# A change to a kernel

A Trainium2 kernel in raw Bass. Each change is traced through the code before it is run; then its result is given, and at the end why.

## The inputs

The reference program's inputs, by name, type and shape:

~~~text
r_x_dense: float32 [512, 13]
r_x_sparse: int32 [512, 26]
L0_rec_emb_tables: float32 [26, 12500, 32]
L0_rec_lin_tables: float32 [26, 12500]
L0_rec_W0: float32 [845, 1024]
L0_rec_b0: float32 [1024]
L0_rec_W1: float32 [1024, 512]
L0_rec_b1: float32 [512]
L0_rec_W2: float32 [512, 256]
L0_rec_b2: float32 [256]
L0_rec_Wout: float32 [256, 1]
L0_rec_bout: float32 [1]
~~~

## The kernel

This version passes the check below.

~~~python
from contextlib import ExitStack
import concourse.bass as bass
from concourse import mybir
ALU = mybir.AluOpType
ACT = mybir.ActivationFunctionType
AX = mybir.AxisListType
F32 = mybir.dt.float32
I32 = mybir.dt.int32
U8 = mybir.dt.uint8
P = 128
BLOCK = 32
BANK = 512
QUADS = 6
SLICES = QUADS + 1
TAIL_SLICE = QUADS
ORDER = [TAIL_SLICE] + list(range(QUADS))
BLOCKS = 16
RING = 4
QUARTERS = P // BLOCK
BY_ROW = ((4, 7), (4, 11), (4, 15))
LOADED = 8
BATCHES = len(BY_ROW) * P // LOADED
ACT_WEIGHTS = range(16, 18)
ACT_SINGLE = [range(18 + n, 19 + n) for n in range(10)]
SP_BATCHES = (range(0, 16), range(28, 48))
def gather_order():
    order = [(TAIL_SLICE, 0)]
    for b in range(BLOCKS):
        if b % 2 == 1 and b != BLOCKS - 1:
            order.append((TAIL_SLICE, b // 2 + 1))
        order += [(q, b) for q in range(QUADS) if (q, b) not in BY_ROW]
    return order
def deepfm(nc, table, slots, single_slots, w0, w1, w2, dense_t, columns, bias, out_weights, out):
    rows, ROW = table.shape
    D = ROW - 1
    BATCH = out.shape[0]
    EXTRA = dense_t.shape[0]
    IN, H1 = w0.shape
    H2, H3 = w2.shape
    PAIR = P // 2
    TAIL = PAIR + EXTRA
    FEATURES = (IN - EXTRA) // D
    VOCAB = rows // FEATURES
    PAIRS = BLOCKS // 2
    GATHERS = slots.shape[2]
    ROW_BYTES = 4 * ROW
    FIRST = 2 * QUADS + 2
    M1, M2, M3 = H1 // P, H2 // P, H3 // P
    assert BATCH == BLOCKS * BLOCK and D == BLOCK and QUADS * P + TAIL == IN and H3 == 2 * P
    BOUT, SEL = 0, 1
    COLUMNS = columns.shape[1]
    with ExitStack() as ctx:
        def sb(name, shape, dt=F32):
            return ctx.enter_context(nc.sbuf_tensor(name, shape, dt))
        def ps(name, shape):
            return ctx.enter_context(nc.psum_tensor(name, shape, F32))
        def sem(name):
            return ctx.enter_context(nc.semaphore(name))
        slot = sb("slot", [P, 2, GATHERS], I32)
        wrap = sb("wrap", [P, GATHERS])
        wrapped = sb("wrapped", [P, GATHERS])
        low = sb("low", [P, GATHERS])
        row_id = sb("row_id", [P, GATHERS], I32)
        single_slot = sb("single_slot", [BATCHES, 3, LOADED], I32)
        single_wrap = sb("single_wrap", [BATCHES, LOADED])
        single_wrapped = sb("single_wrapped", [BATCHES, LOADED])
        single_low = sb("single_low", [BATCHES, LOADED])
        first_byte = sb("first_byte", [BATCHES, LOADED], I32)
        quad_rows = sb("quad_rows", [P, QUADS, BLOCKS, ROW])
        pair_rows = sb("pair_rows", [P, PAIRS, ROW])
        x_t = sb("x_t", [P, SLICES, BATCH])
        w0_sb = sb("w0_sb", [P, SLICES, H1])
        w1_sb = sb("w1_sb", [P, M1, H2])
        w2_sb = sb("w2_sb", [P, M2, H3])
        col = sb("col", [P, COLUMNS])
        weight = sb("weight", [P, 1])
        warm = sb("warm", [1, 1])
        quad_squares = sb("quad_squares", [P, BLOCKS, QUADS, D])
        pair_squares = sb("pair_squares", [P, PAIRS, D])
        quad_sq = sb("quad_sq", [P, BLOCKS])
        pair_sq = sb("pair_sq", [P, PAIRS])
        quad_lin = sb("quad_lin", [P, BLOCKS])
        part = sb("part", [P, BLOCKS])
        pair_part = sb("pair_part", [P, PAIRS])
        emb_sum = sb("emb_sum", [P, BATCH])
        bias_row = sb("bias_row", [1, H2 + H3])
        one_row = sb("one_row", [1, BLOCK])
        out_weight = sb("out_weight", [P, H3 // QUARTERS])
        r1 = sb("r1", [P, BLOCKS, H1 // QUARTERS])
        r2 = sb("r2", [P, BLOCKS, H2 // QUARTERS])
        h1_t = sb("h1_t", [P, BLOCKS, M1, BLOCK])
        h2_t = sb("h2_t", [P, BLOCKS, M2, BLOCK])
        r3 = sb("r3", [P, BLOCKS, H3 // QUARTERS])
        dnn = sb("dnn", [P, BLOCKS])
        s_sq = sb("s_sq", [P, BATCH])
        probs = sb("probs", [1, BATCH])
        ps1 = ps("ps1", [P, M1 // 2, 2, BANK // 2])
        ps2 = ps("ps2", [P, M2 // 2, 2, BANK // 2])
        ps3 = ps("ps3", [P, M3, BANK // 2])
        ps_row = ps("ps_row", [P, BANK])
        slot_loaded = [sem(f"slot_loaded{n}") for n in range(2)]
        single_slot_loaded = sem("single_slot_loaded")
        single_step = sem("single_step")
        first_bytes_ready = sem("first_bytes_ready")
        row_landed = [sem(f"row_landed{n}") for n in range(len(BY_ROW))]
        col_loaded = sem("col_loaded")
        dense_loaded = sem("dense_loaded")
        w0_loaded = [sem(f"w0_loaded{k}") for k in range(SLICES)]
        w1_loaded = [sem(f"w1_loaded{k}") for k in range(2)]
        w2_loaded = sem("w2_loaded")
        warm_set = sem("warm_set")
        id_step = sem("id_step")
        ids_ready = sem("ids_ready")
        stored = sem("stored")
        weight_set = sem("weight_set")
        zeroed = sem("zeroed")
        one_set = sem("one_set")
        bias_loaded = sem("bias_loaded")
        out_weight_loaded = sem("out_weight_loaded")
        pair_gathered = [sem(f"pair_gathered{n}") for n in range(BLOCKS // 2)]
        gathered = [[sem(f"gathered{b}_{q}") for q in range(QUADS)] for b in range(RING)]
        x_ready = [sem(f"x_ready{b}") for b in range(BLOCKS)]
        l0_done = sem("l0_done")
        r1_ready = sem("r1_ready")
        h1_t_ready = sem("h1_t_ready")
        l1_done = sem("l1_done")
        r2_ready = sem("r2_ready")
        h2_t_ready = sem("h2_t_ready")
        l2_done = sem("l2_done")
        dnn_ready = sem("dnn_ready")
        emb_step = sem("emb_step")
        emb_ready = sem("emb_ready")
        squares_ready = sem("squares_ready")
        lin_ready = sem("lin_ready")
        pair_part_ready = sem("pair_part_ready")
        part_ready = sem("part_ready")
        part_full = sem("part_full")
        s_done = sem("s_done")
        s_sq_ready = sem("s_sq_ready")
        logit_done = sem("logit_done")
        probs_ready = sem("probs_ready")
        l0_out = [[ps1[:, 2 * n + half, 0, 0:P] for half in range(2)] for n in range(2)]
        l1_out = ps2[:, 0, 0, 0:H2 // QUARTERS]
        l2_out = ps2[:, 1, 0, 0:H3 // QUARTERS]
        s_out = ps3[0:BLOCK, 0, 0:D]
        row_out = ps_row[0:1, 0:BLOCK]
        cols = [slice(b * BLOCK, (b + 1) * BLOCK) for b in range(BLOCKS)]
        block = ctx.enter_context(nc.Block())
        table_bytes = table.rearrange("a b -> (a b)").bitcast(U8)
        def fetch_rows(queue, engine, batches):
            queue.wait_ge(first_bytes_ready, 1)
            for batch in batches:
                _, at = nc.values_load_multi_w_load_instructions(
                    first_byte[batch:batch + 1, :], engines=[engine], min_val=0, max_val=(rows - 1) * ROW_BYTES,
                    skip_runtime_bounds_check_because="VectorE has clamped these rows into the table")
                for single, byte in enumerate(at, batch * LOADED):
                    unit, p = divmod(single, P)
                    q, b = BY_ROW[unit]
                    queue.dma_start(quad_rows[p:p + 1, q, b, :].bitcast(U8),
                                    table_bytes[bass.ds(byte, ROW_BYTES)].rearrange("(a b) -> a b", a=1)
                                    ).then_inc(row_landed[unit], 16)
        @block.sync
        def _(sp):
            sp.dma_start(slot[:, :, 0:FIRST], slots[:, :, 0:FIRST]).then_inc(slot_loaded[0], 16)
            sp.dma_start(single_slot[:], single_slots).then_inc(single_slot_loaded, 16)
            sp.dma_start(slot[:, :, FIRST:GATHERS], slots[:, :, FIRST:GATHERS]).then_inc(slot_loaded[1], 16)
            for batches in SP_BATCHES:
                fetch_rows(sp, mybir.EngineType.SP, batches)
            whole = out.rearrange("(a b) -> a b", a=1)
            last = (BLOCKS - 1) * BLOCK
            sp.wait_ge(probs_ready, BLOCKS - 1)
            sp.dma_start(whole[:, 0:last], probs[:, 0:last]).then_inc(stored, 16)
            sp.wait_ge(probs_ready, BLOCKS)
            sp.dma_start(whole[:, last:], probs[:, last:]).then_inc(stored, 16)
            sp.wait_ge(stored, 32)
        @block.gpsimd
        def _(pool):
            def gather(done, dst, at):
                pool.indirect_dma_start(
                    out=dst, out_offset=None, in_=table,
                    in_offset=bass.IndirectOffsetOnAxis(ap=row_id[:, at:at + 1], axis=0),
                ).then_inc(done, 16)
            pool.wait_ge(ids_ready, 1)
            for at, (k, b) in enumerate(gather_order()):
                if at == FIRST:
                    pool.wait_ge(ids_ready, 2)
                if k == TAIL_SLICE:
                    gather(pair_gathered[b], pair_rows[:, b, :], at)
                else:
                    if k == 0 and b >= RING:
                        pool.wait_ge(x_ready[b - RING], SLICES)
                    gather(gathered[b % RING][k], quad_rows[:, k, b, :], at)
        @block.vector
        def _(dve):
            nc.vector.memset(warm[:], 0.0).then_inc(warm_set, 1)
            nc.vector.memset(weight[:], 0.5).then_inc(weight_set, 1)
            def row_ids(piece, some):
                raw, row0 = slot[:, 0, some], slot[:, 1, some]
                dve.wait_ge(slot_loaded[piece], 16)
                nc.vector.tensor_scalar(wrap[:, some], raw, 0.0, float(VOCAB), ALU.is_lt, ALU.mult
                                        ).then_inc(id_step, 1)
                nc.vector.scalar_tensor_tensor(low[:, some], raw, float(VOCAB - 1), row0, ALU.min, ALU.add
                                               ).then_inc(id_step, 1)
                dve.wait_ge(id_step, 3 * piece + 2)
                nc.vector.tensor_tensor(wrapped[:, some], wrap[:, some], low[:, some], ALU.add
                                        ).then_inc(id_step, 1)
                dve.wait_ge(id_step, 3 * piece + 3)
                nc.vector.tensor_tensor(row_id[:, some], wrapped[:, some], row0, ALU.max).then_inc(ids_ready, 1)
            row_ids(0, slice(0, FIRST))
            raw, row0, byte0 = (single_slot[:, n, :] for n in range(3))
            dve.wait_ge(single_slot_loaded, 16)
            nc.vector.tensor_scalar(single_wrap[:], raw, 0.0, float(VOCAB), ALU.is_lt, ALU.mult).then_inc(single_step, 1)
            nc.vector.scalar_tensor_tensor(single_low[:], raw, float(VOCAB - 1), row0, ALU.min, ALU.add
                                           ).then_inc(single_step, 1)
            dve.wait_ge(single_step, 2)
            nc.vector.tensor_tensor(single_wrapped[:], single_wrap[:], single_low[:], ALU.add).then_inc(single_step, 1)
            dve.wait_ge(single_step, 3)
            nc.vector.scalar_tensor_tensor(first_byte[:], single_wrapped[:], float(ROW_BYTES), byte0, ALU.mult, ALU.max
                                           ).then_inc(first_bytes_ready, 1)
            row_ids(1, slice(FIRST, GATHERS))
            nc.vector.memset(s_sq[:], 0.0).then_inc(zeroed, 1)
            nc.vector.memset(one_row[:], 1.0).then_inc(one_set, 1)
            def turn_quads(n, quads):
                for q in quads:
                    if (q, n) in BY_ROW:
                        dve.wait_ge(row_landed[BY_ROW.index((q, n))], P * 16)
                    else:
                        before = sum((q, b) not in BY_ROW for b in range(n % RING, n, RING))
                        dve.wait_ge(gathered[n % RING][q], before * 16 + 16)
                    nc.vector.transpose(x_t[:, q, cols[n]], quad_rows[:, q, n, 0:D]
                                        ).then_inc(x_ready[n], 1)
            def sum_block(n):
                half, pair = n % 2, n // 2
                rows_ = slice(half * PAIR, (half + 1) * PAIR)
                dve.wait_ge(x_ready[n], SLICES)
                nc.vector.tensor_reduce(emb_sum[:, cols[n]],
                                        x_t[:, 0:QUADS, cols[n]].rearrange("p q b -> p b q"),
                                        AX.X, ALU.add).then_inc(emb_step, 1)
                nc.vector.tensor_reduce(quad_lin[:, n:n + 1], quad_rows[:, :, n:n + 1, D].rearrange("p q n -> p n q"),
                                        AX.X, ALU.add).then_inc(lin_ready, 1)
                dve.wait_ge(emb_step, n + 1)
                nc.vector.tensor_tensor(emb_sum[0:PAIR, cols[n]], emb_sum[0:PAIR, cols[n]],
                                        x_t[0:PAIR, TAIL_SLICE, cols[n]], ALU.add).then_inc(emb_ready, 1)
                dve.wait_ge(lin_ready, n + 1)
                dve.wait_ge(squares_ready, n + 1)
                nc.vector.scalar_tensor_tensor(part[:, n:n + 1], quad_sq[:, n:n + 1], -0.5, quad_lin[:, n:n + 1],
                                               ALU.mult, ALU.add).then_inc(part_ready, 1)
                if half == 0:
                    nc.vector.scalar_tensor_tensor(pair_part[:, pair:pair + 1], pair_sq[:, pair:pair + 1], -0.5,
                                                   pair_rows[:, pair, D:D + 1], ALU.mult, ALU.add
                                                   ).then_inc(pair_part_ready, 1)
                dve.wait_ge(part_ready, n + 1)
                dve.wait_ge(pair_part_ready, n // 2 + 1)
                nc.vector.tensor_tensor(part[rows_, n:n + 1], part[rows_, n:n + 1], pair_part[rows_, pair:pair + 1],
                                        ALU.add).then_inc(part_full, 1)
            def turn_pair(n):
                dve.wait_ge(pair_gathered[n // 2], 16)
                for h in range(2):
                    nc.vector.transpose(x_t[0:PAIR, TAIL_SLICE, cols[n + h]],
                                        pair_rows[h * PAIR:(h + 1) * PAIR, n // 2, 0:D]
                                        ).then_inc(x_ready[n + h], 1)
            turn_pair(0)
            turn_quads(0, range(QUADS))
            dve.wait_ge(out_weight_loaded, 16)
            for n in range(BLOCKS):
                more = n + 1 < BLOCKS
                for part_ in range(2):
                    dve.wait_ge(l0_done, 2 * n + part_ + 1)
                    nc.vector.tensor_scalar(r1[:, n, part_ * P:(part_ + 1) * P], l0_out[n % 2][part_], 0.0, None,
                                            ALU.max).then_inc(r1_ready, 1)
                    dve.wait_ge(r1_ready, 2 * n + part_ + 1)
                    nc.vector.transpose(h1_t[:, n, part_ * M1 // 2:(part_ + 1) * M1 // 2, :],
                                        r1[:, n, part_ * P:(part_ + 1) * P].rearrange("p (c i) -> p c i", i=BLOCK)
                                        ).then_inc(h1_t_ready, 1)
                if more:
                    if n % 2 == 0 and n + 2 < BLOCKS:
                        turn_pair(n + 2)
                    turn_quads(n + 1, [0])
                sum_block(n)
                if more:
                    turn_quads(n + 1, [1])
                dve.wait_ge(l1_done, n + 1)
                nc.vector.tensor_scalar(r2[:, n, :], l1_out, 0.0, None, ALU.max).then_inc(r2_ready, 1)
                dve.wait_ge(r2_ready, n + 1)
                nc.vector.transpose(h2_t[:, n], r2[:, n, :].rearrange("p (c i) -> p c i", i=BLOCK)
                                    ).then_inc(h2_t_ready, 1)
                if more:
                    turn_quads(n + 1, [2])
                dve.wait_ge(l2_done, n + 1)
                nc.vector.scalar_tensor_tensor(r3[:, n, :], l2_out, 0.0, out_weight[:], ALU.max, ALU.mult,
                                               accum_out=dnn[:, n:n + 1]).then_inc(dnn_ready, 1)
                if more:
                    turn_quads(n + 1, [3, 4, 5])
        @block.tensor
        def _(pe):
            def quarter(weights, j):
                return weights.rearrange("p (c j i) -> p j c i", j=QUARTERS, i=BLOCK)[:, j]
            def in_quarter(ps_, j):
                return ps_[j * BLOCK:(j + 1) * BLOCK, :].rearrange("p (c i) -> p c i", i=BLOCK)
            def l0_slices(n, places):
                for i in places:
                    k = ORDER[i]
                    rows_ = TAIL if k == TAIL_SLICE else P
                    if n == 0:
                        pe.wait_ge(w0_loaded[k], 16)
                    pe.wait_ge(x_ready[n], i + 1)
                    for half in range(2):
                        some = slice(half * M1 // 2, (half + 1) * M1 // 2)
                        for j in range(QUARTERS):
                            mm = nc.tensor.matmul(in_quarter(l0_out[n % 2][half], j), x_t[0:rows_, k, cols[n]],
                                                  quarter(w0_sb[0:rows_, k, :], j)[:, some],
                                                  start=(i == 0), stop=(i == SLICES - 1), skip_group_check=True)
                        if i == SLICES - 1:
                            mm.then_inc(l0_done, 1)
            def l1_bias(n):
                for j in range(QUARTERS):
                    nc.tensor.matmul(in_quarter(l1_out, j), one_row[:], quarter(bias_row[:, 0:H2], j),
                                     start=True, stop=False, skip_group_check=True)
            def l1_all(n):
                for c in range(M1):
                    if c % (M1 // 2) == 0:
                        if n == 0:
                            pe.wait_ge(w1_loaded[c // (M1 // 2)], 16)
                        pe.wait_ge(h1_t_ready, 2 * n + c // (M1 // 2) + 1)
                    for j in range(QUARTERS):
                        mm = nc.tensor.matmul(in_quarter(l1_out, j), h1_t[:, n, c, :],
                                              quarter(w1_sb[:, c, :], j), start=False, stop=(c == M1 - 1),
                                              skip_group_check=True)
                mm.then_inc(l1_done, 1)
            def l2_all(n):
                for j in range(QUARTERS):
                    nc.tensor.matmul(in_quarter(l2_out, j), one_row[:], quarter(bias_row[:, H2:], j),
                                     start=True, stop=False, skip_group_check=True)
                if n == 0:
                    pe.wait_ge(w2_loaded, 16)
                pe.wait_ge(h2_t_ready, n + 1)
                for c in range(M2):
                    for j in range(QUARTERS):
                        mm = nc.tensor.matmul(in_quarter(l2_out, j), h2_t[:, n, c, :],
                                              quarter(w2_sb[:, c, :], j), start=False, stop=(c == M2 - 1),
                                              skip_group_check=True)
                mm.then_inc(l2_done, 1)
            def sum_features(n):
                pe.wait_ge(emb_ready, n + 1)
                nc.tensor.matmul(s_out, col[:, SEL:SEL + BLOCK], emb_sum[:, cols[n]], start=True, stop=True
                                 ).then_inc(s_done, 1)
            def logits(n):
                if n > 0:
                    pe.wait_ge(probs_ready, n)
                pe.wait_ge(part_full, n + 1)
                nc.tensor.matmul(row_out, part[:, n:n + 1], col[:, SEL:SEL + BLOCK],
                                 start=True, stop=False, skip_group_check=True)
                pe.wait_ge(s_sq_ready, n + 1)
                nc.tensor.matmul(row_out, weight[:], s_sq[:, cols[n]], start=False, stop=False,
                                 skip_group_check=True)
                pe.wait_ge(dnn_ready, n + 1)
                nc.tensor.matmul(row_out, dnn[:, n:n + 1], col[:, SEL:SEL + BLOCK],
                                 start=False, stop=True, skip_group_check=True).then_inc(logit_done, 1)
            pe.wait_ge(dense_loaded, 16)
            pe.wait_ge(col_loaded, 16)
            pe.wait_ge(weight_set, 1)
            pe.wait_ge(one_set, 1)
            pe.wait_ge(bias_loaded, 16)
            l0_slices(0, range(SLICES))
            for n in range(BLOCKS):
                more = n + 1 < BLOCKS
                l1_bias(n)
                if more:
                    l0_slices(n + 1, [0])
                l1_all(n)
                if more:
                    l0_slices(n + 1, [1, 2])
                sum_features(n)
                l2_all(n)
                if more:
                    l0_slices(n + 1, [3])
                logits(n)
                if more:
                    l0_slices(n + 1, [4, 5, 6])
        @block.scalar
        def _(act):
            act.wait_ge(slot_loaded[0], 16)
            act.dma_start(x_t[PAIR:TAIL, TAIL_SLICE, :], dense_t).then_inc(dense_loaded, 16)
            act.dma_start(w0_sb[0:TAIL, TAIL_SLICE, :], w0[QUADS * P:IN, :]).then_inc(w0_loaded[TAIL_SLICE], 16)
            act.dma_start(col[:], columns).then_inc(col_loaded, 16)
            for k in range(QUADS):
                act.dma_start(w0_sb[:, k, :], w0[k * P:k * P + P, :]).then_inc(w0_loaded[k], 16)
            act.dma_start(bias_row[:], bias).then_inc(bias_loaded, 16)
            act.dma_start(out_weight[:], out_weights).then_inc(out_weight_loaded, 16)
            fetch_rows(act, mybir.EngineType.Activation, ACT_WEIGHTS)
            w1_rows = w1.rearrange("(m p) n -> p m n", p=P)
            half = M1 // 2
            for n in range(2):
                act.dma_start(w1_sb[:, n * half:(n + 1) * half, :], w1_rows[:, n * half:(n + 1) * half, :]
                              ).then_inc(w1_loaded[n], 16)
            act.dma_start(w2_sb[:], w2.rearrange("(m p) n -> p m n", p=P)).then_inc(w2_loaded, 16)
            act.wait_ge(warm_set, 1)
            nc.scalar.activation(warm[:], warm[:], ACT.Sigmoid)
            act.wait_ge(col_loaded, 16)
            for n in range(BLOCKS):
                act.wait_ge(x_ready[n], SLICES)
                if n % 2 == 0:
                    nc.scalar.activation(pair_squares[:, n // 2, :], pair_rows[:, n // 2, 0:D], ACT.Square,
                                         accum_out=pair_sq[:, n // 2:n // 2 + 1])
                nc.scalar.activation(quad_squares[:, n], quad_rows[:, :, n, 0:D], ACT.Square,
                                     accum_out=quad_sq[:, n:n + 1]).then_inc(squares_ready, 1)
                if n < len(ACT_SINGLE):
                    fetch_rows(act, mybir.EngineType.Activation, ACT_SINGLE[n])
                act.wait_ge(zeroed, 1)
                act.wait_ge(s_done, n + 1)
                nc.scalar.activation(s_sq[0:BLOCK, cols[n]], s_out, ACT.Square).then_inc(s_sq_ready, 1)
                act.wait_ge(logit_done, n + 1)
                nc.scalar.activation(probs[:, cols[n]], row_out, ACT.Sigmoid,
                                     bias=col[0:1, BOUT:BOUT + 1]).then_inc(probs_ready, 1)
def kernel(r_x_dense, r_x_sparse, L0_rec_emb_tables, L0_rec_lin_tables, L0_rec_W0, L0_rec_b0,
           L0_rec_W1, L0_rec_b1, L0_rec_W2, L0_rec_b2, L0_rec_Wout, L0_rec_bout):
    import numpy as np
    import concourse.bacc as bacc
    from concourse.bass_utils import run_bass_kernel_spmd
    emb, lin = np.asarray(L0_rec_emb_tables), np.asarray(L0_rec_lin_tables)
    features, vocab, d = emb.shape
    batch = r_x_sparse.shape[0]
    per_quad = P // BLOCK
    blocks = batch // BLOCK
    table = np.concatenate([emb, lin[:, :, None]], axis=2).reshape(features * vocab, d + 1)
    def by_gather(x):
        x = x.reshape(blocks, BLOCK, features).transpose(0, 2, 1)
        columns = []
        for k, b in gather_order():
            if k == TAIL_SLICE:
                columns.append(x[2 * b:2 * b + 2, QUADS * per_quad:, :].reshape(P))
            else:
                columns.append(x[b, k * per_quad:(k + 1) * per_quad, :].reshape(P))
        return np.stack(columns, axis=1)
    first_row = np.broadcast_to(np.arange(0, features * vocab, vocab, dtype=np.int32), (batch, features))
    slots = np.stack([by_gather(np.asarray(r_x_sparse)), by_gather(first_row)], axis=1)
    def by_row(x):
        x = x.reshape(blocks, BLOCK, features).transpose(0, 2, 1)
        return np.concatenate([x[b, q * per_quad:(q + 1) * per_quad, :].reshape(P) for q, b in BY_ROW])
    row_bytes = 4 * (d + 1)
    single_slots = np.stack([by_row(np.asarray(r_x_sparse)).reshape(BATCHES, LOADED),
                             by_row(first_row).reshape(BATCHES, LOADED),
                             by_row(first_row * np.int32(row_bytes)).reshape(BATCHES, LOADED)], axis=1)
    bout = np.broadcast_to(np.asarray(L0_rec_bout).reshape(1, 1), (P, 1))
    sel = np.tile(np.eye(BLOCK, dtype=np.float32), (per_quad, per_quad))
    columns = np.concatenate([bout, sel], axis=1)
    dense = np.asarray(r_x_dense)
    arrays = {
        "table": table, "slots": slots, "single_slots": single_slots,
        "w0": np.concatenate([np.asarray(L0_rec_W0), np.asarray(L0_rec_b0)[None, :]], axis=0),
        "w1": np.asarray(L0_rec_W1), "w2": np.asarray(L0_rec_W2),
        "dense_t": np.concatenate([dense.T, np.ones((1, batch), dense.dtype)], axis=0), "columns": columns,
        "bias": np.concatenate([np.asarray(L0_rec_b1), np.asarray(L0_rec_b2)])[None, :],
        "out_weights": np.repeat(np.asarray(L0_rec_Wout).reshape(-1, per_quad, BLOCK).transpose(1, 0, 2).reshape(per_quad, -1),
                              BLOCK, axis=0),
    }
    arrays = {k: np.ascontiguousarray(a) for k, a in arrays.items()}
    nc = bacc.Bacc("TRN2", target_bir_lowering=False, num_devices=1)
    args = [nc.dram_tensor(k, a.shape, mybir.dt.from_np(a.dtype), kind="ExternalInput").ap()
            for k, a in arrays.items()]
    out = nc.dram_tensor("out", (batch,), F32, kind="ExternalOutput").ap()
    deepfm(nc, *args, out)
    r = run_bass_kernel_spmd(nc, [arrays], core_ids=[0])
    return r.results[0]["out"]
~~~

## The check

Each version is built for the chip and then run in the instruction-level simulator with its race detector on. The run must end, and the outputs must be finite and agree with the reference within bounds. A version can fail by a data race, a semaphore race, a deadlock, NaN or inf, wrong values, a read of memory that it has not written, or a refusal by the build. The simulator fills memory that was never written with NaN and refuses most reads of bytes that still belong to an earlier tile. The race detector takes semaphore waits and drains, with what follows from them, as order. Queue order serves between TensorE's matmuls and transposes, except in the row-tile case below; on another engine it does not order a compute instruction's write after an earlier compute instruction's read, whatever the distance. It also counts as data races, when nothing orders them, two engines on one PSUM bank and 32-partition quadrant, reads included; two matmuls from different row tiles of one tiling mode into one bank and quadrant; and two Pool instructions in which different Q7 cores both read or both write the same 16 partitions, the cores being counted from each operand's start partition. A wait on an engine's compute instruction covers its earlier compute instructions. Most reads of SBUF or PSUM bytes last written under another tensor's name are refused, padding included.

## Change 1, to the kernel above

~~~diff
--- before.py
+++ after.py
@@ -17,12 +17,11 @@
 BLOCKS = 16
 RING = 4
 QUARTERS = P // BLOCK
-BY_ROW = ((4, 7), (4, 11), (4, 15))
-LOADED = 8
+BY_ROW = ((4, 6), (4, 10), (4, 15))
+LOADED = 32
 BATCHES = len(BY_ROW) * P // LOADED
-ACT_WEIGHTS = range(16, 18)
-ACT_SINGLE = [range(18 + n, 19 + n) for n in range(10)]
-SP_BATCHES = (range(0, 16), range(28, 48))
+SP_ROWS = [(unit * P + a, n) for unit in range(3) for a, n in ((0, 32), (32, 32), (64, 32), (96, 16))]
+ACT_ROWS = {2: (112, 16), 6: (P + 112, 16), 10: (2 * P + 112, 16)}
 def gather_order():
     order = [(TAIL_SLICE, 0)]
     for b in range(BLOCKS):
@@ -30,7 +29,7 @@
             order.append((TAIL_SLICE, b // 2 + 1))
         order += [(q, b) for q in range(QUADS) if (q, b) not in BY_ROW]
     return order
-def deepfm(nc, table, slots, single_slots, w0, w1, w2, dense_t, columns, bias, out_weights, out):
+def deepfm(nc, table, slots, single_slots, w0, w1, w2, dense_t, columns, spreads, out):
     rows, ROW = table.shape
     D = ROW - 1
     BATCH = out.shape[0]
@@ -83,9 +82,8 @@
         part = sb("part", [P, BLOCKS])
         pair_part = sb("pair_part", [P, PAIRS])
         emb_sum = sb("emb_sum", [P, BATCH])
-        bias_row = sb("bias_row", [1, H2 + H3])
-        one_row = sb("one_row", [1, BLOCK])
-        out_weight = sb("out_weight", [P, H3 // QUARTERS])
+        spread = sb("spread", [P, (H3 + H2 + H3) // QUARTERS])
+        zero_row = sb("zero_row", [1, P])
         r1 = sb("r1", [P, BLOCKS, H1 // QUARTERS])
         r2 = sb("r2", [P, BLOCKS, H2 // QUARTERS])
         h1_t = sb("h1_t", [P, BLOCKS, M1, BLOCK])
@@ -114,9 +112,11 @@
         stored = sem("stored")
         weight_set = sem("weight_set")
         zeroed = sem("zeroed")
-        one_set = sem("one_set")
-        bias_loaded = sem("bias_loaded")
-        out_weight_loaded = sem("out_weight_loaded")
+        zero_row_set = sem("zero_row_set")
+        spread_loaded = sem("spread_loaded")
+        opened = sem("opened")
+        l1_biased = sem("l1_biased")
+        l2_biased = sem("l2_biased")
         pair_gathered = [sem(f"pair_gathered{n}") for n in range(BLOCKS // 2)]
         gathered = [[sem(f"gathered{b}_{q}") for q in range(QUADS)] for b in range(RING)]
         x_ready = [sem(f"x_ready{b}") for b in range(BLOCKS)]
@@ -142,30 +142,34 @@
         l0_out = [[ps1[:, 2 * n + half, 0, 0:P] for half in range(2)] for n in range(2)]
         l1_out = ps2[:, 0, 0, 0:H2 // QUARTERS]
         l2_out = ps2[:, 1, 0, 0:H3 // QUARTERS]
+        out_weight = spread[:, 0:H3 // QUARTERS]
+        l1_bias = spread[:, H3 // QUARTERS:(H3 + H2) // QUARTERS]
+        l2_bias = spread[:, (H3 + H2) // QUARTERS:]
         s_out = ps3[0:BLOCK, 0, 0:D]
         row_out = ps_row[0:1, 0:BLOCK]
         cols = [slice(b * BLOCK, (b + 1) * BLOCK) for b in range(BLOCKS)]
         block = ctx.enter_context(nc.Block())
         table_bytes = table.rearrange("a b -> (a b)").bitcast(U8)
-        def fetch_rows(queue, engine, batches):
+        def fetch_rows(queue, engine, first, count):
+            batch, at = divmod(first, LOADED)
             queue.wait_ge(first_bytes_ready, 1)
-            for batch in batches:
-                _, at = nc.values_load_multi_w_load_instructions(
-                    first_byte[batch:batch + 1, :], engines=[engine], min_val=0, max_val=(rows - 1) * ROW_BYTES,
-                    skip_runtime_bounds_check_because="VectorE has clamped these rows into the table")
-                for single, byte in enumerate(at, batch * LOADED):
-                    unit, p = divmod(single, P)
-                    q, b = BY_ROW[unit]
-                    queue.dma_start(quad_rows[p:p + 1, q, b, :].bitcast(U8),
-                                    table_bytes[bass.ds(byte, ROW_BYTES)].rearrange("(a b) -> a b", a=1)
-                                    ).then_inc(row_landed[unit], 16)
+            _, bytes_ = nc.values_load_multi_w_load_instructions(
+                first_byte[batch:batch + 1, at:at + count], engines=[engine], min_val=0,
+                max_val=(rows - 1) * ROW_BYTES,
+                skip_runtime_bounds_check_because="VectorE has clamped these rows into the table")
+            for single, byte in enumerate(bytes_, first):
+                unit, p = divmod(single, P)
+                q, b = BY_ROW[unit]
+                queue.dma_start(quad_rows[p:p + 1, q, b, :].bitcast(U8),
+                                table_bytes[bass.ds(byte, ROW_BYTES)].rearrange("(a b) -> a b", a=1)
+                                ).then_inc(row_landed[unit], 16)
         @block.sync
         def _(sp):
             sp.dma_start(slot[:, :, 0:FIRST], slots[:, :, 0:FIRST]).then_inc(slot_loaded[0], 16)
             sp.dma_start(single_slot[:], single_slots).then_inc(single_slot_loaded, 16)
             sp.dma_start(slot[:, :, FIRST:GATHERS], slots[:, :, FIRST:GATHERS]).then_inc(slot_loaded[1], 16)
-            for batches in SP_BATCHES:
-                fetch_rows(sp, mybir.EngineType.SP, batches)
+            for first, count in SP_ROWS:
+                fetch_rows(sp, mybir.EngineType.SP, first, count)
             whole = out.rearrange("(a b) -> a b", a=1)
             last = (BLOCKS - 1) * BLOCK
             sp.wait_ge(probs_ready, BLOCKS - 1)
@@ -194,6 +198,7 @@
         def _(dve):
             nc.vector.memset(warm[:], 0.0).then_inc(warm_set, 1)
             nc.vector.memset(weight[:], 0.5).then_inc(weight_set, 1)
+            nc.vector.memset(zero_row[:], 0.0).then_inc(zero_row_set, 1)
             def row_ids(piece, some):
                 raw, row0 = slot[:, 0, some], slot[:, 1, some]
                 dve.wait_ge(slot_loaded[piece], 16)
@@ -219,7 +224,6 @@
                                            ).then_inc(first_bytes_ready, 1)
             row_ids(1, slice(FIRST, GATHERS))
             nc.vector.memset(s_sq[:], 0.0).then_inc(zeroed, 1)
-            nc.vector.memset(one_row[:], 1.0).then_inc(one_set, 1)
             def turn_quads(n, quads):
                 for q in quads:
                     if (q, n) in BY_ROW:
@@ -230,8 +234,6 @@
                     nc.vector.transpose(x_t[:, q, cols[n]], quad_rows[:, q, n, 0:D]
                                         ).then_inc(x_ready[n], 1)
             def sum_block(n):
-                half, pair = n % 2, n // 2
-                rows_ = slice(half * PAIR, (half + 1) * PAIR)
                 dve.wait_ge(x_ready[n], SLICES)
                 nc.vector.tensor_reduce(emb_sum[:, cols[n]],
                                         x_t[:, 0:QUADS, cols[n]].rearrange("p q b -> p b q"),
@@ -241,6 +243,9 @@
                 dve.wait_ge(emb_step, n + 1)
                 nc.vector.tensor_tensor(emb_sum[0:PAIR, cols[n]], emb_sum[0:PAIR, cols[n]],
                                         x_t[0:PAIR, TAIL_SLICE, cols[n]], ALU.add).then_inc(emb_ready, 1)
+            def finish_part(n):
+                half, pair = n % 2, n // 2
+                rows_ = slice(half * PAIR, (half + 1) * PAIR)
                 dve.wait_ge(lin_ready, n + 1)
                 dve.wait_ge(squares_ready, n + 1)
                 nc.vector.scalar_tensor_tensor(part[:, n:n + 1], quad_sq[:, n:n + 1], -0.5, quad_lin[:, n:n + 1],
@@ -261,7 +266,10 @@
                                         ).then_inc(x_ready[n + h], 1)
             turn_pair(0)
             turn_quads(0, range(QUADS))
-            dve.wait_ge(out_weight_loaded, 16)
+            dve.wait_ge(spread_loaded, 16)
+            dve.wait_ge(opened, 2)
+            nc.vector.tensor_copy(l1_out, l1_bias).then_inc(l1_biased, 1)
+            nc.vector.tensor_copy(l2_out, l2_bias).then_inc(l2_biased, 1)
             for n in range(BLOCKS):
                 more = n + 1 < BLOCKS
                 for part_ in range(2):
@@ -285,10 +293,15 @@
                 nc.vector.transpose(h2_t[:, n], r2[:, n, :].rearrange("p (c i) -> p c i", i=BLOCK)
                                     ).then_inc(h2_t_ready, 1)
                 if more:
+                    nc.vector.tensor_copy(l1_out, l1_bias).then_inc(l1_biased, 1)
                     turn_quads(n + 1, [2])
                 dve.wait_ge(l2_done, n + 1)
-                nc.vector.scalar_tensor_tensor(r3[:, n, :], l2_out, 0.0, out_weight[:], ALU.max, ALU.mult,
+                nc.vector.scalar_tensor_tensor(r3[:, n, :], l2_out, 0.0, out_weight, ALU.max, ALU.mult,
                                                accum_out=dnn[:, n:n + 1]).then_inc(dnn_ready, 1)
+                if more:
+                    dve.wait_ge(dnn_ready, n + 1)
+                    nc.vector.tensor_copy(l2_out, l2_bias).then_inc(l2_biased, 1)
+                finish_part(n)
                 if more:
                     turn_quads(n + 1, [3, 4, 5])
         @block.tensor
@@ -312,11 +325,16 @@
                                                   start=(i == 0), stop=(i == SLICES - 1), skip_group_check=True)
                         if i == SLICES - 1:
                             mm.then_inc(l0_done, 1)
-            def l1_bias(n):
-                for j in range(QUARTERS):
-                    nc.tensor.matmul(in_quarter(l1_out, j), one_row[:], quarter(bias_row[:, 0:H2], j),
-                                     start=True, stop=False, skip_group_check=True)
+            def open_sums():
+                pe.wait_ge(zero_row_set, 1)
+                for out_ in (l1_out, l2_out):
+                    width = out_.shape[1]
+                    for j in range(QUARTERS):
+                        mm = nc.tensor.matmul(out_[j * BLOCK:(j + 1) * BLOCK, :], zero_row[:, 0:BLOCK],
+                                              zero_row[:, 0:width], start=True, stop=False, skip_group_check=True)
+                    mm.then_inc(opened, 1)
             def l1_all(n):
+                pe.wait_ge(l1_biased, n + 1)
                 for c in range(M1):
                     if c % (M1 // 2) == 0:
                         if n == 0:
@@ -328,9 +346,7 @@
                                               skip_group_check=True)
                 mm.then_inc(l1_done, 1)
             def l2_all(n):
-                for j in range(QUARTERS):
-                    nc.tensor.matmul(in_quarter(l2_out, j), one_row[:], quarter(bias_row[:, H2:], j),
-                                     start=True, stop=False, skip_group_check=True)
+                pe.wait_ge(l2_biased, n + 1)
                 if n == 0:
                     pe.wait_ge(w2_loaded, 16)
                 pe.wait_ge(h2_t_ready, n + 1)
@@ -356,27 +372,25 @@
                 pe.wait_ge(dnn_ready, n + 1)
                 nc.tensor.matmul(row_out, dnn[:, n:n + 1], col[:, SEL:SEL + BLOCK],
                                  start=False, stop=True, skip_group_check=True).then_inc(logit_done, 1)
+            open_sums()
             pe.wait_ge(dense_loaded, 16)
             pe.wait_ge(col_loaded, 16)
             pe.wait_ge(weight_set, 1)
-            pe.wait_ge(one_set, 1)
-            pe.wait_ge(bias_loaded, 16)
             l0_slices(0, range(SLICES))
             for n in range(BLOCKS):
                 more = n + 1 < BLOCKS
-                l1_bias(n)
                 if more:
                     l0_slices(n + 1, [0])
                 l1_all(n)
                 if more:
                     l0_slices(n + 1, [1, 2])
+                if n > 0:
+                    logits(n - 1)
                 sum_features(n)
                 l2_all(n)
                 if more:
-                    l0_slices(n + 1, [3])
-                logits(n)
-                if more:
-                    l0_slices(n + 1, [4, 5, 6])
+                    l0_slices(n + 1, [3, 4, 5, 6])
+            logits(BLOCKS - 1)
         @block.scalar
         def _(act):
             act.wait_ge(slot_loaded[0], 16)
@@ -385,15 +399,17 @@
             act.dma_start(col[:], columns).then_inc(col_loaded, 16)
             for k in range(QUADS):
                 act.dma_start(w0_sb[:, k, :], w0[k * P:k * P + P, :]).then_inc(w0_loaded[k], 16)
-            act.dma_start(bias_row[:], bias).then_inc(bias_loaded, 16)
-            act.dma_start(out_weight[:], out_weights).then_inc(out_weight_loaded, 16)
-            fetch_rows(act, mybir.EngineType.Activation, ACT_WEIGHTS)
+            act.dma_start(spread[:], spreads).then_inc(spread_loaded, 16)
             w1_rows = w1.rearrange("(m p) n -> p m n", p=P)
             half = M1 // 2
             for n in range(2):
                 act.dma_start(w1_sb[:, n * half:(n + 1) * half, :], w1_rows[:, n * half:(n + 1) * half, :]
                               ).then_inc(w1_loaded[n], 16)
             act.dma_start(w2_sb[:], w2.rearrange("(m p) n -> p m n", p=P)).then_inc(w2_loaded, 16)
+            def sigmoid(n):
+                act.wait_ge(logit_done, n + 1)
+                nc.scalar.activation(probs[:, cols[n]], row_out, ACT.Sigmoid,
+                                     bias=col[0:1, BOUT:BOUT + 1]).then_inc(probs_ready, 1)
             act.wait_ge(warm_set, 1)
             nc.scalar.activation(warm[:], warm[:], ACT.Sigmoid)
             act.wait_ge(col_loaded, 16)
@@ -404,14 +420,15 @@
                                          accum_out=pair_sq[:, n // 2:n // 2 + 1])
                 nc.scalar.activation(quad_squares[:, n], quad_rows[:, :, n, 0:D], ACT.Square,
                                      accum_out=quad_sq[:, n:n + 1]).then_inc(squares_ready, 1)
-                if n < len(ACT_SINGLE):
-                    fetch_rows(act, mybir.EngineType.Activation, ACT_SINGLE[n])
-                act.wait_ge(zeroed, 1)
+                if n == 0:
+                    act.wait_ge(zeroed, 1)
+                else:
+                    sigmoid(n - 1)
                 act.wait_ge(s_done, n + 1)
                 nc.scalar.activation(s_sq[0:BLOCK, cols[n]], s_out, ACT.Square).then_inc(s_sq_ready, 1)
-                act.wait_ge(logit_done, n + 1)
-                nc.scalar.activation(probs[:, cols[n]], row_out, ACT.Sigmoid,
-                                     bias=col[0:1, BOUT:BOUT + 1]).then_inc(probs_ready, 1)
+                if n in ACT_ROWS:
+                    fetch_rows(act, mybir.EngineType.Activation, *ACT_ROWS[n])
+            sigmoid(BLOCKS - 1)
 def kernel(r_x_dense, r_x_sparse, L0_rec_emb_tables, L0_rec_lin_tables, L0_rec_W0, L0_rec_b0,
            L0_rec_W1, L0_rec_b1, L0_rec_W2, L0_rec_b2, L0_rec_Wout, L0_rec_bout):
     import numpy as np
@@ -441,6 +458,8 @@
     single_slots = np.stack([by_row(np.asarray(r_x_sparse)).reshape(BATCHES, LOADED),
                              by_row(first_row).reshape(BATCHES, LOADED),
                              by_row(first_row * np.int32(row_bytes)).reshape(BATCHES, LOADED)], axis=1)
+    def spread(x):
+        return np.repeat(np.asarray(x).reshape(-1, per_quad, BLOCK).transpose(1, 0, 2).reshape(per_quad, -1), BLOCK, axis=0)
     bout = np.broadcast_to(np.asarray(L0_rec_bout).reshape(1, 1), (P, 1))
     sel = np.tile(np.eye(BLOCK, dtype=np.float32), (per_quad, per_quad))
     columns = np.concatenate([bout, sel], axis=1)
@@ -450,9 +469,7 @@
         "w0": np.concatenate([np.asarray(L0_rec_W0), np.asarray(L0_rec_b0)[None, :]], axis=0),
         "w1": np.asarray(L0_rec_W1), "w2": np.asarray(L0_rec_W2),
         "dense_t": np.concatenate([dense.T, np.ones((1, batch), dense.dtype)], axis=0), "columns": columns,
-        "bias": np.concatenate([np.asarray(L0_rec_b1), np.asarray(L0_rec_b2)])[None, :],
-        "out_weights": np.repeat(np.asarray(L0_rec_Wout).reshape(-1, per_quad, BLOCK).transpose(1, 0, 2).reshape(per_quad, -1),
-                              BLOCK, axis=0),
+        "spreads": np.concatenate([spread(L0_rec_Wout), spread(L0_rec_b1), spread(L0_rec_b2)], axis=1),
     }
     arrays = {k: np.ascontiguousarray(a) for k, a in arrays.items()}
     nc = bacc.Bacc("TRN2", target_bir_lowering=False, num_devices=1)
~~~

### Trace

1. Hunks in order.
 - Constants: `BY_ROW` becomes (4,6),(4,10),(4,15); `LOADED` 8→32, so `BATCHES` is 12; `SP_ROWS` and `ACT_ROWS` are new.
 - Signature: `bias`, `out_weights` give way to `spreads`.
 - SBUF: `bias_row`, `one_row`, `out_weight` go; `spread` and `zero_row` come.
 - Semaphores: `one_set`, `bias_loaded`, `out_weight_loaded` go; `zero_row_set`, `spread_loaded`, `opened`, `l1_biased`, `l2_biased` come.
 - `fetch_rows` takes first and count.
 - VectorE: memset of `zero_row`; `sum_block` split into itself and `finish_part`; copies of biases into `l1_out` and `l2_out`.
 - TensorE: `open_sums`, no bias matmuls, `logits(n-1)` before `sum_features(n)`.
 - ScalarE: one `spread` DMA, `sigmoid(n-1)` delayed, `ACT_ROWS` fetches.
 - Host: `spread()` helper and array `spreads`.

2. Row coverage. Per unit SP takes 32+32+32+16 = 112 rows and ACT 16 from 112. `divmod(96, 32)` = (3, 0) with columns 0:16; `divmod(112, 32)` = (3, 16) with 16:32. Unit 1: 240 gives (7, 16); unit 2: 368 gives (11, 16). All 384 rows are fetched once, so `row_landed[unit]` reaches 128·16 = 2048, which is exactly what `turn_quads` waits for. No partial count is used, so mixed queues cannot confuse it. The host reshapes to (12, 32), matching `[BATCHES, 3, LOADED]`.

3. Gather semaphores with the new `BY_ROW`. Ring 2, q=4: gathers exist for blocks 2 and 14 only. For n=14, `range(2, 14, 4)` is 2, 6, 10, `before` = 1, wait 32: two gathers, correct. Ring 3, q=4: blocks 3, 7, 11; n=11 has `before` = 2, wait 48. The increments of block 14 follow Pool's `x_ready[10]` wait. `gather_order` still puts (TAIL,0), six, (TAIL,1), six in the first 14 = `FIRST`. Host and device both call it, so columns agree.

4. Do 32 values at once exhaust registers on SP? The load covers 32 elements and each value lives until its DMA. ACT holds 16. The printed lines do not show the register limit and the Trainium skill does not say. This stays an open risk, not a finding.

5. Late ACT fetches: could DVE wait for rows ACT has not issued because ACT waits for DVE? Unit 0 is issued in ACT trip 2 after `s_done` ≥ 3; DVE needs it in trip 5 for block 6. Unit 1: ACT trip 6, DVE trip 9. Unit 2: ACT trip 10, DVE trip 14. ACT trip 2 needs only `x_ready[2]`, `logit_done` 2 and `s_done` 3, all from trips up to 2. No cycle.

6. Shapes. `l0_out` covers two halves of 128 columns against `H1 // QUARTERS`, so H1=1024, M1=8. `ps1` takes M1//2 = 4 banks. `H3` is 256, so `ps3` takes one bank, `ps_row` one. `ps2` must hold indices 0 and 1; the remaining two banks give M2=4, H2=512. Then `spread` is (256+512+256)/4 = 256 columns: `out_weight` 0:64, `l1_bias` 64:192, `l2_bias` 192:256, matching output widths 64, 128, 64. Host concatenates Wout, b1, b2 in that order. SBUF use shrinks: 3072+128+256 removed, 1024+512+672 added.

7. Bias layout. `spread(x)` reshapes to (c, 4, 32), transposes to (4, c, 32), repeats each quarter on 32 partitions. `quarter` uses `(c j i) -> p j c i` and `in_quarter` `(c i)`. Partition quarter j, column c·32+i holds unit c·128+j·32+i in both. Values match.

8. Does accumulation onto VectorE data work? The PSUM page of the Trainium skill says a VectorE write neither sets nor clears the written bits, and that a seed is overwritten where the bit is clear. Here `open_sums` runs `start=True` on each of four quadrants of bank 0 and bank 1 of `ps2`, columns 0:128 and 0:64, leaving bits set there. Each start clears only its own bank and quadrant. No later matmul with `start=True` targets `ps2`: the bias matmuls are gone, `l0` starts are in `ps1`, `s_out` in `ps3`, `row_out` in `ps_row`. `stop=True` changes no bits by the same page. So all `start=False` matmuls add to the copied bias on every trip. `zero_row` is [1,128], covering both 0:32 and 0:128, and memset precedes `zero_row_set`.

9. Order on `l1_out`. First: `opened` ≥ 2, copy, `l1_biased`=1; `l1_all(0)` waits 1. Trip n: PE finishes, `l1_done` n+1; DVE reads into `r2`, waits `r2_ready` n+1, transposes, copies, `l1_biased` = n+2; `l1_all(n+1)` waits n+2. Is the write after the read on VectorE ordered? The `r2_ready` wait sits between. At n=7 the value is 9 and `l1_all(8)` waits 9. At n=15 no copy is made and none is awaited. Bank conflicts between DVE and PE are excluded by the same chain.

10. Order on `l2_out`. DVE waits `l2_done`, reads with `accum_out`, then `dve.wait_ge(dnn_ready, n + 1)` before the copy. `l2_all(n)` waits `l2_biased` n+1: initial 1 plus n. Concurrent work on bank 0 and bank 1 of `ps2` touches different banks. The K=1 opening matmuls and K=128 matmuls are separated by the DVE round trip, so row tiles cannot overlap.

11. `s_out` reuse: `logits(n)` formerly stood between `sum_features(n)` and the next. Now `sum_features(n)` follows `logits(n-1)`, which waits `s_sq_ready` n, i.e. ACT's read of block n-1. At n=0 there is no predecessor. Closed by that line.

12. `row_out` reuse: `logits(n)` waits `probs_ready` n, set by `sigmoid(n-1)` in ACT trip n. PE issues `logits(n)` in trip n+1. `sigmoid(n-1)` needs `logits(n-1)` from PE trip n, placed before `sum_features(n)`, while ACT calls it before its `s_done` n+1 wait. Orders agree. The last block is served by `logits(15)` and `sigmoid(15)`, giving `probs_ready` 16 for SP.

13. Cross-engine progress in trip n. PE: `l0` place 0 of n+1 needs only the tail turned earlier; places 1, 2 need q0, q1, which DVE turns before its `l1_done` wait. `logits(n-1)` needs `part_full` n and `dnn_ready` n from DVE trip n-1. `sum_features(n)` needs `emb_ready`, before the `l1_done` wait. `l2_all(n)` needs the h2 transpose. Places 3..6 need q2 to q5; q3 to q5 follow `finish_part(n)`, which waits `squares_ready` n+1. ACT gives that at the start of trip n, before waiting for `logit_done` n. No cycle, first, middle or last trip.

14. Split of `sum_block`: `finish_part` keeps waits on `lin_ready`, `squares_ready`, `part_ready`, `pair_part_ready`. For odd n, n//2+1 was reached on the even trip. `pair_sq` precedes `squares_ready` on ScalarE; the wait on the later instruction covers it. `part` is read by PE only after `part_full`.

15. Removed waits: `one_set` and `bias_loaded` guarded only removed buffers. `out_weight` is now within `spread`, guarded by `spread_loaded`. `zeroed` is waited once at n=0 on ScalarE; `s_sq_ready` carries it to PE. Argument order of the dictionary equals the signature.

16. Weighing: no fault follows from the printed lines. The riskiest new access is the VectorE seed in PSUM, closed by `open_sums` with `opened` and by `l1_biased`/`l2_biased`. The residual doubt is the 32-register load, which could only be a build refusal. The forecast is a pass.

Verdict before the run: it passes the check (chance of passing: 85 in 100).

### Result

The version passed the check.

## Why change 1 passed

A near version deadlocked:

~~~text
DeadlockException: Deadlock detected!
simulate(): machine quiescent with 50 timeline(s) still parked — deadlock:
  core 0 I-1088: parked on SemWait { wait: SyncWait { sync_type: semaphore, id: 197, ant_name: Some("probs_ready"), wait_mode: sem_ge_imm, wait_value: Some(15), wait_reg: None }, receive_overhead_ns: 0 }
  core 0 I-1220: parked on SemWait { wait: SyncWait { sync_type: semaphore, id: 165, ant_name: Some("x_ready2"), wait_mode: sem_ge_imm, wait_value: Some(7), wait_reg: None }, receive_overhead_ns: 8 }
[cut]
~~~

From that version to this one (the hunks that bear on the fault; one other is left out):

~~~diff
--- before.py
+++ after.py
@@ -246,4 +244,7 @@
                 nc.vector.tensor_tensor(emb_sum[0:PAIR, cols[n]], emb_sum[0:PAIR, cols[n]],
                                         x_t[0:PAIR, TAIL_SLICE, cols[n]], ALU.add).then_inc(emb_ready, 1)
+            def finish_part(n):
+                half, pair = n % 2, n // 2
+                rows_ = slice(half * PAIR, (half + 1) * PAIR)
                 dve.wait_ge(lin_ready, n + 1)
                 dve.wait_ge(squares_ready, n + 1)
@@ -301,4 +302,6 @@
                     dve.wait_ge(dnn_ready, n + 1)
                     nc.vector.tensor_copy(l2_out, l2_bias).then_inc(l2_biased, 1)
+                finish_part(n)
+                if more:
                     turn_quads(n + 1, [3, 4, 5])
         @block.tensor
@@ -404,4 +407,8 @@
                               ).then_inc(w1_loaded[n], 16)
             act.dma_start(w2_sb[:], w2.rearrange("(m p) n -> p m n", p=P)).then_inc(w2_loaded, 16)
+            def sigmoid(n):
+                act.wait_ge(logit_done, n + 1)
+                nc.scalar.activation(probs[:, cols[n]], row_out, ACT.Sigmoid,
+                                     bias=col[0:1, BOUT:BOUT + 1]).then_inc(probs_ready, 1)
             act.wait_ge(warm_set, 1)
             nc.scalar.activation(warm[:], warm[:], ACT.Sigmoid)
@@ -414,13 +421,13 @@
                 nc.scalar.activation(quad_squares[:, n], quad_rows[:, :, n, 0:D], ACT.Square,
                                      accum_out=quad_sq[:, n:n + 1]).then_inc(squares_ready, 1)
+                if n == 0:
+                    act.wait_ge(zeroed, 1)
+                else:
+                    sigmoid(n - 1)
+                act.wait_ge(s_done, n + 1)
+                nc.scalar.activation(s_sq[0:BLOCK, cols[n]], s_out, ACT.Square).then_inc(s_sq_ready, 1)
                 if n in ACT_ROWS:
                     fetch_rows(act, mybir.EngineType.Activation, *ACT_ROWS[n])
-                if n == 0:
-                    act.wait_ge(zeroed, 1)
-                act.wait_ge(s_done, n + 1)
-                nc.scalar.activation(s_sq[0:BLOCK, cols[n]], s_out, ACT.Square).then_inc(s_sq_ready, 1)
-                act.wait_ge(logit_done, n + 1)
-                nc.scalar.activation(probs[:, cols[n]], row_out, ACT.Sigmoid,
-                                     bias=col[0:1, BOUT:BOUT + 1]).then_inc(probs_ready, 1)
+            sigmoid(BLOCKS - 1)
 def kernel(r_x_dense, r_x_sparse, L0_rec_emb_tables, L0_rec_lin_tables, L0_rec_W0, L0_rec_b0,
            L0_rec_W1, L0_rec_b1, L0_rec_W2, L0_rec_b2, L0_rec_Wout, L0_rec_bout):
~~~

The easiest place to break was the loop among PE, DVE and ACT, since `logits(n - 1)` now runs in PE trip n, behind `l0_slices(n + 1, [1, 2])`. Here ACT issues the squares of block n before `sigmoid(n - 1)`, so `squares_ready` n+1 never waits for `logit_done` n. DVE also turns quad 1 before `finish_part(n)` waits for those squares.

The near version had neither. In trip 0 ACT waited for `logit_done` 1. PE issues `logits(0)` in trip 1, after place 2 of block 2, which waits `x_ready[2]` ≥ 3. DVE had given 2 (tail and quad 0) and stood in `sum_block(1)` at `squares_ready` ≥ 2, before `turn_quads(2, [1])`. ACT gives that increment only in trip 1.

The message fits: I-1220, parked on `x_ready2` ≥ 7, is likely Pool's wait before block 6's gathers; I-1088, on `probs_ready` ≥ 15, is SP's. Both are victims; the printed part shows no wait of the cycle itself.

The deciding rule comes from the code: each engine's stream meets its waits in order. Whether either move alone would suffice: not run. The starting kernel was safe because `logits(n)` stood in PE trip n.

The bias seed holds because `open_sums` sets the written bits and no later `start=True` touches `ps2`.

The trace in hindsight. Step 13 decided it: it follows PE, DVE and ACT through trip n and notes that ACT gives `squares_ready` "before waiting for `logit_done` n", the link the near version lacked. Step 12 supports it with the matching order of `logits` and `sigmoid`. Step 16 ranked the PSUM seed as riskiest, though the near run failed in the ordering.

Step 5 is false in "ACT trip 2 needs only `x_ready[2]`, `logit_done` 2 and `s_done` 3": `fetch_rows` also waits `first_bytes_ready` ≥ 1, which DVE gives before its main loop, so no cycle follows.

Step 4 rested on an unprinted register limit; the pass settles that the build accepts the 32-value loads. The result also settles the seeded sums in the simulator, not on a chip.

To carry over. When a consumer's matmul is moved one trip later on TensorE, check that the engine waiting for it first issues every increment that other engines need to reach that matmul, tracing the first two trips with semaphore values.
